# A change to a kernel

A Trainium2 kernel in raw Bass. Each change is traced through the code before it is run; then its result is given, and at the end why.

## The inputs

From the reference program:

~~~python
kernel_name = 'mk_seq_preln_d1_jaxref_r8_a2981b'
_drawn_inputs = setup_inputs
def setup_inputs(seed: int=0):
    np.random.seed(seed)
    _w = jnp.asarray
    def _L0_attn_setup():
        import jax, jax.numpy as jnp
        import numpy as np
        D_K, D_MODEL, NUM_HEADS = (64, 128, 16)
        def _xavier(key, shape):
            fan_in, fan_out = (shape[-2], shape[-1])
            limit = float(np.sqrt(6.0 / (fan_in + fan_out)))
            return jax.random.uniform(key, shape, jnp.float32, -limit, limit)
        key = jax.random.key(seed)
        kx, kq, kk, kv, ko = jax.random.split(key, 5)
        x = jax.random.normal(kx, (2, 256, D_MODEL), dtype=jnp.float32)
        w_q = _xavier(kq, (NUM_HEADS, D_MODEL, D_K))
        w_k = _xavier(kk, (NUM_HEADS, D_MODEL, D_K))
        w_v = _xavier(kv, (NUM_HEADS, D_MODEL, D_K))
        w_o = _xavier(ko, (NUM_HEADS * D_K, D_MODEL))
        return {'x': x, 'w_q': w_q, 'w_k': w_k, 'w_v': w_v, 'w_o': w_o}
    _L0_attn_in = _L0_attn_setup()
    def _L0_ffn_setup():
        import math
        import jax, jax.numpy as jnp
        import numpy as np
        B, S, D, F, E = (8, 256, 128, 512, 8)
        CAPACITY_FACTOR = 1.0
        key = jax.random.key(seed)
        k1, k2, k3, k4 = jax.random.split(key, 4)
        x = jax.random.normal(k1, (B, S, D), dtype=jnp.float32)
        Wr = jax.random.normal(k2, (D, E), dtype=jnp.float32) * (1.0 / math.sqrt(D))
        W1 = jax.random.normal(k3, (E, D, F), dtype=jnp.float32) * (1.0 / math.sqrt(D))
        W2 = jax.random.normal(k4, (E, F, D), dtype=jnp.float32) * (1.0 / math.sqrt(F))
        return {'x': x, 'Wr': Wr, 'W1': W1, 'W2': W2}
    _L0_ffn_in = _L0_ffn_setup()
    _d = {'L0_attn_x': _L0_attn_in['x'], 'L0_attn_w_q': _L0_attn_in['w_q'], 'L0_attn_w_k': _L0_attn_in['w_k'], 'L0_attn_w_v': _L0_attn_in['w_v'], 'L0_attn_w_o': _L0_attn_in['w_o'], 'L0_ffn_Wr': _L0_ffn_in['Wr'], 'L0_ffn_W1': _L0_ffn_in['W1'], 'L0_ffn_W2': _L0_ffn_in['W2']}
    _x0 = _d['L0_attn_x']
    _d['L0_attn_x'] = jax.random.normal(jax.random.fold_in(jax.random.key(seed), 1), (4, 1024, 128), dtype=_x0.dtype)
    del _x0
    return _d
def setup_inputs(seed=0):
    import zlib
    import numpy as np
    out = dict(_drawn_inputs(seed))
    spreads = {}
    factors = {}
    for name, (base, spread) in spreads.items():
        noise = np.random.default_rng([zlib.crc32(name.encode()), seed]).standard_normal(out[name].shape)
        drawn = base * np.exp(spread * noise) if base else spread * noise
        out[name] = jnp.asarray(drawn.astype(out[name].dtype))
    for name, factor in factors.items():
        out[name] = (out[name] * factor).astype(out[name].dtype)
    return out
~~~

## The kernel

This version passes the check below. Parts that the changes do not touch are left out, as marked.

~~~python
from contextlib import ExitStack
import concourse.bass as bass
from concourse import mybir
F32 = mybir.dt.float32
F32R = mybir.dt.float32r
I32 = mybir.dt.int32
U32 = mybir.dt.uint32
BF16 = mybir.dt.bfloat16
ALU = mybir.AluOpType
ACT = mybir.ActivationFunctionType
AX_X = mybir.AxisListType.X
P = 128
HALF = 512
EPS = 1e-5
OCTS = 4
def block_kernel(nc, x_in, w_q, w_k, w_v, w_o, w_r, w_1, w_2, out):
    B, S, D = x_in.shape
    H, _, DK = w_q.shape
    E, _, F = w_1.shape
    T = B * S
    TT = T // P
    QT = S // P
    KT = S // P
    HT = HALF // P
    PAIRS = B * H // 2
    HALVES = 2 * PAIRS
    HP = H // 2
    CAP = -(-T // E)
    FC = F // P
    ST = CAP // P
# ... lines 31 to 35 left out
    out_t = out.rearrange("b (n p) d -> b p n d", p=P)
# ... lines 37 to 40 left out
    W = 2 * D + 2
    slots_d = nc.dram_tensor("tokens_by_slot", (E * CAP, W), F32, kind="Internal").ap()
    out_rows = out.rearrange("b s d -> (b s) d")
    with ExitStack() as ctx:
        def sb(name, shape, dt=F32):
            return ctx.enter_context(nc.sbuf_tensor(name, shape, dt))
        def sem(name):
            return ctx.enter_context(nc.semaphore(name))
        x2 = sb("x2", [P, TT * D])
# ... lines 50 to 53 left out
        moments = sb("moments", [P, 2 * B, QT, 2])
        moment_parts = sb("moment_parts", [P, QT, 6])
        roots = sb("roots", [P, 2 * B, 3, QT])
# ... lines 57 to 82 left out
        wo = [sb(f"wo{i}", [P, D]) for i in range(2)]
# ... lines 84 to 87 left out
        acc = [sb(f"acc{i}", [P, S]) for i in range(2)]
        zr = [sb(f"zr{i}", [P, HALF]) for i in range(2)]
        zT = [sb(f"zT{i}", [P, HALF]) for i in range(2)]
        sums = sb("sums", [P, HALF])
        mxw = [sb(f"mxw{i}", [P, 2 * HT]) for i in range(2)]
        mxt = [sb(f"mxt{i}", [2 * HT, P], F32R) for i in range(2)]
        ones = sb("ones", [P, DK])
        XE = min(E, KT * S // (ST * W))
# ... lines 96 to 98 left out
        def P_tile(kt, p):
            at = (2 * kt + p) * HALF
            return ring[:, at:at + HALF]
        def P_both(kt):
            return ring[:, kt * S:(kt + 1) * S]
        ps_w = ctx.enter_context(nc.psum_tensor("ps_w", [P, 2 * S], F32))
        ps_m = [ctx.enter_context(nc.psum_tensor(f"ps_m{i}", [P, S], F32)) for i in range(2)]
        ps_s = [ps_w[:, i * HALF:(i + 1) * HALF] for i in range(3)]
        ps_z = ps_w[:, 3 * HALF:4 * HALF]
        ps_v = [[m[:, :] for m in ps_m], [ps_w[:, 0:S], ps_w[:, S:2 * S]]]
        lent_qk, lent_turn = ps_m[1][:, 0:HALF], ps_m[1][:, HALF:S]
        lent_out, lent_max = ps_m[0][:, 0:HALF], ps_m[0][:, HALF:S]
# ... lines 111 to 124 left out
        moments_ready = sem("moments_ready")
        root_ready = sem("root_ready")
# ... lines 127 to 152 left out
        sums_done = sem("sums_done")
        sums_copied = sem("sums_copied")
        z_copied = sem("z_copied")
        recip_done = sem("recip_done")
# ... lines 157 to 162 stand in the diff
        w1_loaded = sem("w1_loaded")
        w2_loaded = sem("w2_loaded")
        h2_ready = sem("h2_ready")
        sum_copied = sem("sum_copied")
# ... lines 167 to 175 left out
        index_ready = sem("index_ready")
        scattered = [sem(f"scattered{b}") for b in range(B)]
        residual_stored = sem("residual_stored")
        xe_loaded = [sem(f"xe_loaded{i}") for i in range(XE)]
        xe_turned = sem("xe_turned")
        w1_split = sem("w1_split")
# ... lines 182 to 186 left out
        down_done = sem("down_done")
        ye_ready = sem("ye_ready")
        stored = [sem(f"stored{i}") for i in range(2)]
        def h_tok(b):
            return rows[0][:, :, (b % 2) * D:(b % 2 + 1) * D]
# ... lines 192 to 198 stand in the diff
        first_q = [ps_m[1][:, 0:HALF], ps_s[0]]
# ... lines 200 to 206 stand in the diff
            for j in range(PAIRS):
                pair(j, j % 2, j // HP)
        SPLIT_IN = {0: 0}
        SPLIT_IN.update((HP * b - 2, b) for b in range(1, B))
        def early(j, ahead):
            return j + ahead if 1 <= j + ahead < B else None
        ROUTE_FROM = PAIRS - 9
        assert all(ROUTE_FROM + 2 * b >= HP * (b + 1) + 1 for b in range(1, B - 1)) and ROUTE_FROM + 2 * B <= PAIRS
# ... lines 215 to 221 stand in the diff
        def hot_of(u):
            t = part_of(u)
            return hot_b[:, t.start * E:t.stop * E]
        def steps_of(u, bank):
            nt = ROUTED[u][2]
            return [bank[:, k * QT * E:(k * QT + nt) * E].rearrange("p (t e) -> p t e", e=E) for k in range(3)]
        def known(j, *which):
            return j in which
        @block.sync
        def _(sp):
            for g in range(2):
                sp.dma_start(x2[:, g * HALF:(g + 1) * HALF].rearrange("p (n d) -> p n d", d=D),
                             x_t[0][:, g * HT:(g + 1) * HT, :]).then_inc(x_loaded[0] if g else x_first, 16)
# ... lines 235 to 280 left out
            def place(j, par, use):
# ... lines 282 to 294 left out
                sp.dma_start(keysA[par][p][lo, c].bitcast(F32),
                             qk_rest[s][DK:P, :].bitcast(F32)).then_inc(low_placed[s], 16)
                sp.dma_start(queriesB[par][p][0:DK, c].bitcast(F32),
                             qk_rest[s][0:DK, :].bitcast(F32)).then_inc(low_placed[s], 16)
            def place_max(j, par, h):
                sp.wait_ge(c_copied, 2 * j + h + 1)
                for p in range(2):
                    sp.dma_start(queriesB[par][p][DK:KC, h * HALF:(h + 1) * HALF].bitcast(F32)
                                 .rearrange("o (t q) -> o t q", q=P),
                                 mxt[h][p * HT:(p + 1) * HT, :].bitcast(F32)).then_inc(c_placed, 16)
            def pair(j, par, b):
                nxt = 1 - par
                last = known(j, LAST)
# ... lines 308 to 310 left out
                if not last:
                    if not known(j, 0):
# ... lines 313 to 316 left out
                if not last:
                    if not known(j, 0):
# ... lines 319 to 324 stand in the diff
            in_order(sp, pair)
            sp.wait_ge(scores_ready, UNITS * HALVES)
            sp.dma_start(w1_sb[:, :].rearrange("p (e f) -> p e f", e=E),
                         w_1.rearrange("e d f -> d e f")).then_inc(w1_loaded, 16)
# ... lines 329 to 338 stand in the diff
                if e >= XE:
                    sp.wait_ge(stored[(e - XE) % 2], 16 * ST * ((e - XE) // 2 + 1))
# ... lines 341 to 345 left out
        def _(pool):
# ... lines 347 to 354 left out
            for n in range(4):
                if n > 0:
                    pool.wait_ge(keys_filled, n)
                pool.memset(keysB[n // 2][n % 2][DK:KC, :].bitcast(F32), -1.0).then_inc(keys_filled, 1)
            pool.wait_ge(keys_filled, 4)
            steps = [0]
            def then(ins):
                steps[0] += 1
                ins.then_inc(root_chain, 1)
                pool.wait_ge(root_chain, steps[0])
            def inverse_root(n):
                v, y, t = (roots[:, n, k, :] for k in range(3))
                pool.wait_ge(moments_ready, 2 * n + 2)
                then(pool.tensor_scalar(v, moments[:, n, :, 1], EPS, None, ALU.add))
                then(pool.tensor_scalar(y.bitcast(I32), v.bitcast(I32), -0.5, float(0x5F3759DF), ALU.mult, ALU.add))
                for step in range(3):
                    then(pool.tensor_tensor(t, y, y, ALU.mult))
                    then(pool.tensor_tensor(t, t, v, ALU.mult))
                    then(pool.tensor_scalar(t, t, -0.5, 1.5, ALU.mult, ALU.add))
                    if step < 2:
                        then(pool.tensor_tensor(y, y, t, ALU.mult))
                then(pool.tensor_tensor(y, y, t, ALU.mult))
                then(pool.tensor_tensor(t, moments[:, n, :, 0], y, ALU.mult))
                pool.tensor_scalar(t, t, -1.0, 0.0, ALU.mult, ALU.add).then_inc(root_ready, 1)
            def residual(b):
                pool.wait_ge(h_ready, 2 * b + 2)
                at = x2[:, b * S:(b + 1) * S].rearrange("p (t d) -> p t d", d=D)
                pool.tensor_tensor(at, at, h_tok(b), ALU.add).then_inc(residual_ready, 1)
# ... lines 383 to 390 left out
            def number_rows(b):
                if b == 0:
                    pool.wait_ge(slots_cleared, 16 * (E * CAP // CLEARED))
                if b >= 2:
# ... lines 395 to 404 stand in the diff
                        out=slots_d, in_=rows[b % 2][:, t, :], in_offset=None,
                        out_offset=bass.IndirectOffsetOnAxis(ap=scatter_at[:, i:i + 1].bitcast(U32), axis=0),
                        bounds_check=E * CAP - 1, oob_is_err=False).then_inc(scattered[b], 16)
            def split_low_weights(j, par):
                pool.wait_ge(w_high_split, j - 1)
                pool.tensor_tensor(w_low[par][:, :], wst[par][:, 0:4 * DK], w_high[par][:, :].bitcast(F32),
                                   ALU.subtract).then_inc(w_low_split, 1)
            def split_low_tokens(b, g):
                pool.wait_ge(high_split, 2 * b + g + 1)
                c, at = slice(g * HALF, (g + 1) * HALF), b * S + g * HALF
                pool.tensor_tensor(h_low[:, c], hT[:, at:at + HALF], h_high[:, c].bitcast(F32),
                                   ALU.subtract).then_inc(low_split, 1)
            def add_up(j, h, kt):
                pool.wait_ge(exp_done, 2 * UNITS * j + UNITS * h + 2 * kt + 2)
                if kt == 1:
                    if not (j == 0):
                        pool.wait_ge(sums_done, 2 * j + h - 1)
                    before = P_both(0)
                else:
                    pool.wait_ge(summed, 7 * (2 * j + h) + kt - 1)
                    before = acc[h][:, :]
                pool.tensor_tensor(acc[h][:, :], before, P_both(kt), ALU.add).then_inc(summed, 1)
            def pair(j, par, b):
                for h in range(2):
                    for kt in range(1, KT - LAST_BY_PE if known(j, LAST) and h == 1 else KT):
                        if (h, kt) == (0, 4) and not known(j, LAST - 1, LAST):
                            split_low_weights(j + 2, par)
                        if j in SPLIT_IN and kt == 5:
                            split_low_tokens(SPLIT_IN[j], h)
                        if early(j, 1) is not None and (h, kt) == (1, 1):
                            inverse_root(early(j, 1))
                        if early(j, 0) is not None and (h, kt) == (0, 5):
                            residual(early(j, 0))
                        if routed(j, "a") is not None and (h, kt) == (1, 5):
# ... lines 439 to 453 stand in the diff
                    pool.wait_ge(ye_ready, e * ST + n + 1)
                    pool.indirect_dma_start(
                        out=out_rows, in_=ye[e % 2][:, n * D:(n + 1) * D], in_offset=None,
                        out_offset=bass.IndirectOffsetOnAxis(ap=xe(e)[:, n, W - 1:W].bitcast(U32), axis=0),
                        bounds_check=T - 1, oob_is_err=False).then_inc(stored[e % 2], 16)
        @block.scalar
        def _(act):
            def copy_hT(b, g):
                n = 2 * b + g
                act.wait_ge(h_turned, n + 1)
                act.activation(hT[:, n * HALF:(n + 1) * HALF], turn_bank(b, g),
                               ACT.Copy).then_inc(hT_ready, 1)
            for g in range(2):
                copy_hT(0, g)
            def copy_h2T(b, g):
                if b > 0:
                    act.wait_ge(logits_done, b)
                act.wait_ge(h2_turned, 2 * b + g + 1)
# ... lines 472 to 478 stand in the diff
            def shares(u):
                act.wait_ge(shifted, u + 1)
# ... lines 481 to 487 stand in the diff
                                         bias=roots[:, n, 2, t:t + 1], scale=roots[:, n, 1, t:t + 1])
                ins.then_inc(done, 1)
# ... lines 490 to 494 left out
            def second_norm(b, g):
                act.wait_ge(row_numbers, b + 1)
                normalise(B + b, b, g, lambda t: rows[b % 2][:, t, 0:D], h2_ready)
# ... lines 498 to 502 left out
            def cast_first(done, bank, to, c):
                act.wait_ge(qk_done, done)
                for p, r in enumerate((slice(0, DK), slice(DK, P))):
                    act.activation(to[0][p][r, c], bank[r, :], ACT.Copy).then_inc(first_cast, 1)
            def cast_qk(j, par, use):
                s = use % 2
                bank = qk_bank(j, use)
# ... lines 510 to 519 left out
            def split_high_tokens(b, g):
# ... lines 521 to 523 left out
                c, at = slice(g * HALF, (g + 1) * HALF), b * S + g * HALF
# ... lines 525 to 529 left out
            def copy_max(j, h, bank):
                act.wait_ge(c_turned, 2 * j + h + 1)
                act.activation(mxt[h][:, :], bank[0:2 * HT, 0:P], ACT.Copy).then_inc(c_copied, 1)
            def copy_z(j, h):
# ... lines 534 to 536 left out
                act.activation(zr[h][:, :], ps_z[:, :], ACT.Copy).then_inc(z_copied, 1)
            def copy_sums_out(j, h):
                act.wait_ge(sums_done, 2 * j + h + 1)
                act.wait_ge(z_ready, 2 * j + h)
                act.activation(sums[:, :], ps_s[2][:, :], ACT.Copy).then_inc(sums_copied, 1)
            def unit(j, oct, k):
                h, kt, p = oct // 2, 4 * (oct % 2) + k // 2, k % 2
                if p == 0 and not (known(j, 0) and h == 0):
                    if k == 0:
                        act.wait_ge(pv_done, 4 * j + oct - 1)
                    act.wait_ge(summed, 7 * (2 * j + h - 1) + max(kt, 1))
                act.wait_ge(scores_ready, 2 * UNITS * j + 8 * oct + k + 1)
                act.activation(P_tile(kt, p), ps_s[k % 3][:, :], ACT.Exp, scale=SCALE).then_inc(exp_done, 1)
            def pair(j, par, b):
                nxt = 1 - par
                last = known(j, LAST)
                for oct in range(OCTS):
                    if oct == 0 and not known(j, 0):
                        copy_z(j - 1, 1)
                    if oct == 1 and not known(j, 0):
# ... lines 557 to 563 stand in the diff
                    if known(j, 0) and oct == 0:
                        cast_qk(1, 1, 1)
                    elif oct < 2 and not last:
                        cast_qk(j + 1, nxt, 2 + oct)
                    if oct >= 2 and not known(j, LAST - 1, LAST):
# ... lines 569 to 605 left out
            for g in range(2):
                act.activation(first_keys[:, g * HALF:(g + 1) * HALF], first_k[g], ACT.Copy).then_inc(first_copied, 1)
            copy_max(0, 0, lent_max)
            cast_first(4, first_q[1], queriesA, second_half)
            cast_qk(1, 1, 0)
            copy_v(0, 0, 0, ps_s[2])
# ... lines 612 to 628 stand in the diff
                    act.wait_ge(up_done, FC * (e - 1))
                act.activation(xeT_high[e % 2][:, :], ps_t[e % 2], ACT.Copy).then_inc(xeT_split, 1)
            ps_t = [lent_qk, lent_turn]
            high_tokens(0)
            for e in range(E):
                if e + 1 < E:
                    high_tokens(e + 1)
                if e >= 2:
                    act.wait_ge(down_done, e - 1)
# ... lines 638 to 642 left out
        def _(dve):
            dve.memset(ident[:, :], 1.0).then_inc(dve_consts, 1)
            dve.memset(upper[:, :], 1.0).then_inc(dve_consts, 1)
            dve.memset(ones[:, :], 1.0).then_inc(dve_consts, 1)
            dve.memset(ones_b[:, :], 1.0).then_inc(dve_consts, 1)
            steps = [0]
            def then(ins):
                steps[0] += 1
                ins.then_inc(chain, 1)
                dve.wait_ge(chain, steps[0])
            def find_moments(n, b, g):
                if n > 0:
                    dve.wait_ge(moments_ready, 2 * n + g)
                for t in range(g * HT, (g + 1) * HT):
                    i = b * QT + t
                    ins = dve.bn_stats(moment_parts[:, t, :], x2[:, i * D:(i + 1) * D])
                then(ins)
                for t in range(g * HT, (g + 1) * HT):
                    ins = dve.bn_aggr(moments[:, n, t, :], moment_parts[:, t, :])
                ins.then_inc(moments_ready, 1)
# ... lines 663 to 672 stand in the diff
                    then(dve.tensor_tensor(t, t, v, ALU.mult))
                    then(dve.scalar_tensor_tensor(out=y, in0=t, scalar=1.5, in1=y, op0=ALU.add, op1=ALU.mult))
            def first_norm(g):
                for t in range(g * HT, (g + 1) * HT):
                    ins = dve.tensor_scalar(h_tok(0)[:, t, :], x2[:, t * D:(t + 1) * D], moments[:, 0, t, 0:1],
                                            roots[:, 0, 1, t:t + 1], ALU.subtract, ALU.mult)
# ... lines 679 to 685 stand in the diff
            dve.wait_ge(blank_ready, 1)
            dve.memset(blank[:, W - 1:W].bitcast(I32), T).then_inc(blank_ready, 1)
            def wide(a, nt):
                return a.rearrange("p (t o) -> p t o", o=1).to_broadcast([P, nt, E])
# ... lines 690 to 695 stand in the diff
                top, first_e = (cols[:, k, t] for k in range(2))
                dve.wait_ge(logits_done, u + 1)
                dve.wait_ge(consts, 3)
                then(dve.tensor_reduce(top, made, AX_X, ALU.max))
                dve.tensor_tensor(ex[:, t, :], made, wide(top, nt), ALU.subtract).then_inc(shifted, 1)
                then(dve.tensor_tensor(same, made, wide(top, nt), ALU.is_equal))
                then(dve.scalar_tensor_tensor(out=marked, in0=same, scalar=-float(E), in1=iota_e[:, 0:nt, :],
                                              op0=ALU.mult, op1=ALU.add))
                then(dve.tensor_reduce(first_e, marked, AX_X, ALU.min))
                dve.tensor_tensor(hot_of(u).rearrange("p (t e) -> p t e", e=E), marked, wide(first_e, nt),
                                  ALU.is_equal).then_inc(onehot_ready, 1)
            def add_totals(u):
                dve.wait_ge(onehot_ready, u + 1)
                with nc.allow_low_precision(reason="counts of at most eight tiles are exact"):
                    dve.tensor_reduce(totals[:, u, :], hot_of(u).rearrange("p (t e) -> p e t", e=E), AX_X,
                                      ALU.add).then_inc(totals_ready, 1)
            def find_slots(u, bank):
                nt, t = ROUTED[u][2], part_of(u)
                made, kept, last_step = steps_of(u, bank)
                rank, past = (last_step[:, :, k] for k in range(2))
                first_e, slot = (cols[:, k, t] for k in (1, 2))
                dve.wait_ge(ranks_done, u + 1)
                then(dve.tensor_tensor(kept, made, hot_of(u).rearrange("p (t e) -> p t e", e=E), ALU.mult))
                then(dve.tensor_reduce(rank, kept, AX_X, ALU.add))
                dve.tensor_scalar(past, rank, float(CAP), float(E * CAP), ALU.is_ge, ALU.mult)
                then(dve.scalar_tensor_tensor(out=slot, in0=first_e, scalar=float(CAP), in1=rank,
                                              op0=ALU.mult, op1=ALU.add))
                dve.scalar_tensor_tensor(out=scatter_at[:, t], in0=past, scalar=float(E * CAP), in1=slot,
                                         op0=ALU.add, op1=ALU.add).then_inc(ranks_read, 1)
            def find_shares(u):
                b, t0, nt = ROUTED[u]
                total = cols[:, 3, part_of(u)]
                dve.wait_ge(route_exp, u + 1)
                then(dve.tensor_reduce(total, ex[:, part_of(u), :], AX_X, ALU.add))
                dve.wait_ge(ranks_read, u + 1)
                dve.reciprocal(rows[b % 2][:, t0:t0 + nt, 2 * D], total).then_inc(index_ready, 1)
# ... lines 732 to 738 left out
            def low_first(cast, bank, high, rest, c):
                for p, r in enumerate((slice(0, DK), slice(DK, P))):
                    dve.wait_ge(first_cast, cast + p + 1)
                    dve.tensor_tensor(rest[p][r, c], bank[r, :], high[0][p][r, c].bitcast(F32),
                                      ALU.subtract).then_inc(first_low, 1)
            def reduce_max(v, h, qt, p, banks=0):
                dve.wait_ge(m_done[p], v + 1)
# ... lines 746 to 754 stand in the diff
            def scale_z(j, h):
                dve.wait_ge(recip_done, 4 * (2 * j + h) + 4)
# ... lines 757 to 763 stand in the diff
                at = x2[:, b * S + h * HALF:b * S + (h + 1) * HALF]
                dve.tensor_tensor(at, bank, at, ALU.add).then_inc(wo_added, 1)
            def pair(j, par, b):
                nxt = 1 - par
                first, last = known(j, 0), known(j, LAST)
                before = (j - 1) // HP
# ... lines 770 to 825 left out
            low_qk(1, 0)
            for p in (1, 0):
# ... lines 828 to 851 stand in the diff
                dve.wait_ge(xeT_split, e + 1)
                dve.tensor_tensor(xeT_low[e % 2][:, :], ps_t[e % 2], xeT_high[e % 2][:, :].bitcast(F32),
                                  ALU.subtract).then_inc(xeT_ready, 1)
            for e in range(E):
                piece = slice(e * F, (e + 1) * F)
                dve.wait_ge(w1_split, e + 1)
# ... lines 858 to 860 left out
            for e in range(E):
                if e >= 2:
                    dve.wait_ge(down_done, e - 1)
# ... lines 864 to 874 left out
        def _(pe):
            pe.wait_ge(consts, 3)
            pe.wait_ge(dve_consts, 4)
            def spin(times):
                for _ in range(times):
                    pe.matmul(ps_z[:, 0:P], ident[:, :], ident[:, :], start=True, stop=True)
            def turn_h(b, g):
                pe.wait_ge(h_ready, 2 * b + g + 1)
                for i in range(HT):
                    mm = pe.transpose(turn_bank(b, g)[:, i * P:(i + 1) * P], h_tok(b)[:, HT * g + i, :], ident[:, :])
                mm.then_inc(h_turned, 1)
            def project_qk(j, par, use, b):
                half, p = divmod(use, 2)
                w, c = slice(p * P, (p + 1) * P), slice(half * HALF, (half + 1) * HALF)
                bank = qk_bank(j, use)
                if known(j, 1):
                    pe.wait_ge(w_loaded[par], 48)
                    mm = pe.matmul(bank, wst[par][:, w], hT[:, c], start=True, stop=True)
                else:
# ... lines 894 to 897 left out
                    mm = pe.matmul(bank, w_high[par][:, w], h_high[:, c], start=False, stop=True)
                mm.then_inc(qk_done, 1)
            def project_v(j, par, half, b, bank):
                pe.wait_ge(w_loaded[par], 48 * (j // 2) + 48)
                for i in range(HT):
                    t = b * S + half * HALF + i * P
                    mm = pe.matmul(bank[:, i * P:(i + 1) * P], hT[:, t:t + P],
# ... lines 905 to 909 left out
            def max_scores(v, par, h, qt, banks=0):
# ... lines 911 to 915 left out
                for kh in range(2):
                    for p in (1, 0):
                        r = slice(p * DK, (p + 1) * DK)
                        mm = pe.matmul(ps_v[banks][p][:, kh * HALF:(kh + 1) * HALF], queriesA[par][p][r, at:at + P],
# ... lines 920 to 940 left out
            def scores(j, par, oct, k):
                h, kt, p = oct // 2, 4 * (oct % 2) + k // 2, k % 2
# ... lines 943 to 958 left out
            def values(j, par, oct):
# ... lines 960 to 962 left out
                if oct % 2 == 0 and not (known(j, 0) and oct == 0):
                    pe.wait_ge(z_copied, 2 * j + h)
                for i in range(4):
                    kt = 4 * (oct % 2) + i
                    pe.wait_ge(exp_done, 2 * UNITS * j + 8 * oct + 2 * i + 2)
                    for p in range(2):
                        mm = pe.matmul(ps_z[p * DK:(p + 1) * DK, :],
                                       V[par][:, kt * P + p * DK:kt * P + (p + 1) * DK], P_tile(kt, p),
# ... lines 971 to 982 stand in the diff
                pe.wait_ge(z_ready, 2 * j + h + 1)
                for i in range(HT):
                    mm = pe.matmul(bank[:, i * P:(i + 1) * P], zT[h][:, i * P:(i + 1) * P], wo[par][:, :],
                                   start=True, stop=True)
                mm.then_inc(wo_done, 1)
            def turn_h2(b, g):
                pe.wait_ge(h2_ready, 2 * b + g + 1)
                for i in range(HT):
                    mm = pe.transpose(turn2_bank(b, g)[:, i * P:(i + 1) * P], rows[b % 2][:, HT * g + i, 0:D], ident[:, :])
                mm.then_inc(h2_turned, 1)
            def make_logits(u, bank):
                b, t0, nt = ROUTED[u]
                pe.wait_ge(wr_loaded, 16)
                pe.wait_ge(h2T_ready, 2 * b + (t0 + nt) // HT)
                for t in range(nt):
                    mm = pe.matmul(bank[:, t * E:(t + 1) * E], h2T[:, (t0 + t) * P:(t0 + t + 1) * P], wr[:, :],
                                   start=True, stop=True)
                mm.then_inc(logits_done, 1)
            def count_ranks(u, bank):
                nt = ROUTED[u][2]
                made = steps_of(u, bank)[0]
                pe.wait_ge(onehot_ready, u + 1)
                if u > 0:
                    pe.wait_ge(totals_ready, u)
                pe.matmul(bank[:, 0:nt * E], upper[:, :], hot_of(u), start=True, stop=False, skip_group_check=True)
                for t in range(nt - 1):
                    one = hot_of(u)[:, t * E:(t + 1) * E].rearrange("p (o e) -> p o e", o=1)
                    mm = pe.matmul(made[:, t + 1:nt, :], ones_b[:, :], one.to_broadcast([P, nt - 1 - t, E]),
                                   start=False, stop=(u == 0 and t == nt - 2), skip_group_check=True)
                for w in range(u):
                    mm = pe.matmul(made, ones_b[:, :], totals[:, w:w + 1, :].to_broadcast([P, nt, E]),
                                   start=False, stop=(w == u - 1), skip_group_check=True)
                mm.then_inc(ranks_done, 1)
            def pair(j, par, b):
                nxt = 1 - par
                first, last = known(j, 0), known(j, LAST)
                next_b, second_b = (j + 1) // HP, (j + 2) // HP
                for oct in range(OCTS):
                    all_out = 16 * j + 12 + 4 * oct
# ... lines 1022 to 1028 stand in the diff
                        pe.wait_ge(maxed, all_out - 1)
                        project_qk(j + 1, nxt, 1 if first and oct == 0 else 2 + oct, next_b)
                    if oct >= 2 and not known(j, LAST - 1, LAST):
# ... lines 1032 to 1059 left out
                    if visits:
# ... lines 1061 to 1066 left out
                        if not first and oct in (1, 3):
                            pe.wait_ge(wo_added, 2 * j + oct // 2 - 1)
# ... lines 1069 to 1082 left out
                    def visit(v, second):
                        if oct == 0:
                            max_scores(v, par, 1, 2 + second)
                        elif oct < 3:
                            max_scores(v, nxt, 0, 2 * oct - 2 + second)
                        else:
# ... lines 1089 to 1094 stand in the diff
                    if oct == 2:
                        softmax_sums(j, 0)
                    if visits:
                        visit(v + 1, 1)
            spin(16)
# ... lines 1100 to 1121 left out
            project_v(0, 0, 0, 0, ps_s[2])
            project_v(0, 0, 1, 0, ps_z)
            max_scores(5, 0, 1, 1)
# ... lines 1125 to 1140 stand in the diff
                    pe.wait_ge(xeT_ready, e - 1)
                for i in range(ST):
                    mm = pe.transpose(ps_t[e % 2][:, i * P:(i + 1) * P], xe(e)[:, i, 0:D], ident[:, :])
                mm.then_inc(xe_turned, 1)
            def down(e):
                if e >= 2:
                    pe.wait_ge(ye_ready, ST * (e - 1))
                for i in range(2):
# ... lines 1149 to 1158 stand in the diff
            for e in range(E):
                if e + 1 < E:
                    turn_tokens(e + 1)
# ... lines 1162 to 1191 left out
~~~

## The check

Each version is built for the chip and then run in the instruction-level simulator with its race detector on. The run must end, and the outputs must be finite and agree with the reference within bounds. A version can fail by a data race, a semaphore race, a deadlock, NaN or inf, wrong values, a read of memory that it has not written, or a refusal by the build. The simulator fills memory that was never written with NaN and refuses most reads of bytes that still belong to an earlier tile.

## Change 1, to the kernel above

~~~diff
--- before.py
+++ after.py
@@ -157,6 +157,10 @@
         z_ready = sem("z_ready")
         wo_done = sem("wo_done")
         wo_added = sem("wo_added")
+        last_scaled = sem("last_scaled")
+        last_out = sem("last_out")
+        last_added = sem("last_added")
+        last_down = sem("last_down")
         blank_ready = sem("blank_ready")
         row_numbers = sem("row_numbers")
         slots_cleared = sem("slots_cleared")
@@ -192,7 +196,14 @@
         def turn_bank(b, g):
             return ps_s[g] if b == 0 else lent_turn
         def turn2_bank(b, g):
-            return lent_qk if (g == 1 and b == B - 1) else lent_turn
+            return ps_s[g] if b == B - 1 else lent_turn
+        def sums_bank(j, h):
+            return lent_qk if (j, h) == (LAST, 0) else ps_s[2]
+        last_banks = [lent_out, lent_max, ps_s[1], ps_s[0]]
+        def down_bank(e, st):
+            if e == E - 1:
+                return [lent_out, lent_max, ps_s[2], lent_turn][st][:, 0:P]
+            return [ps_z, lent_out][e % 2][:, st * P:(st + 1) * P]
         def qk_bank(j, use):
             return {(1, 0): ps_s[1], (1, 2): lent_turn}.get((j, use), lent_qk)
         first_k = [ps_m[0][:, g * HALF:(g + 1) * HALF] for g in range(2)]
@@ -200,7 +211,7 @@
         first_keys = ring[:, 0:S]
         first_rest_k, first_rest_q = (a[:, :].bitcast(F32R) for a in acc)
         block = ctx.enter_context(nc.Block())
-        LAST_BY_PE = 2
+        LAST_BY_PE = 4
         CLEAR_FROM, CLEARED = 3, 2 * P
         LAST = PAIRS - 1
         def in_order(engine, pair):
@@ -215,7 +226,7 @@
         def routed(j, role):
             b, odd = divmod(j - ROUTE_FROM - "abcde".index(role), 2)
             return b if odd == 0 and 0 <= b < B - 1 else None
-        ROUTED = [(b, 0, QT) for b in range(B)]
+        ROUTED = [(b, 0, QT) for b in range(B - 1)] + [(B - 1, g * HT, HT) for g in range(2)]
         def part_of(u):
             b, t0, nt = ROUTED[u]
             return slice(b * QT + t0, b * QT + t0 + nt)
@@ -319,6 +330,15 @@
                         sp.wait_ge(wo_done, 2 * j)
                         load_wo(j + 1, nxt)
                     place_max(j + 1, nxt, 0)
+                if j > HP and j % HP == 1:
+                    store_residual(j // HP - 1)
+            def store_residual(b):
+                if b < B - 1:
+                    sp.wait_ge(wo_added, 2 * HP * (b + 1))
+                else:
+                    sp.wait_ge(last_added, 4)
+                sp.dma_start(out_t[b], x2[:, b * S:(b + 1) * S].rearrange("p (n d) -> p n d", d=D)
+                             ).then_inc(residual_stored, 16)
             place_first()
             load_tokens(3)
             sp.dma_start(wr[:, :], w_r).then_inc(wr_loaded, 16)
@@ -329,10 +349,7 @@
             for c in range(FC):
                 sp.dma_start(w2_sb[:, c * E * D:(c + 1) * E * D].rearrange("p (e d) -> p e d", e=E),
                              w_2.rearrange("e (c p) d -> c p e d", p=P)[c]).then_inc(w2_loaded, 16)
-            for b in range(B):
-                sp.wait_ge(wo_added, 2 * HP * (b + 1))
-                sp.dma_start(out_t[b], x2[:, b * S:(b + 1) * S].rearrange("p (n d) -> p n d", d=D)
-                             ).then_inc(residual_stored, 16)
+            store_residual(B - 1)
             for b in range(B):
                 sp.wait_ge(scattered[b], 16 * QT)
             for e in range(E):
@@ -395,10 +412,11 @@
                     pool.wait_ge(scattered[b - 2], 16 * QT)
                 pool.iota(rows[b % 2][:, :, W - 1].bitcast(I32), pattern=[[P, QT]], base=b * S,
                           channel_multiplier=1).then_inc(row_numbers, 1)
-            def scatter(b, tiles):
+            def scatter(u, tiles):
+                b, t0, nt = ROUTED[u]
                 pool.wait_ge(row_numbers, b + 1)
-                pool.wait_ge(index_ready, b + 1)
-                pool.wait_ge(sum_copied, 2 * b + 2)
+                pool.wait_ge(index_ready, u + 1)
+                pool.wait_ge(sum_copied, 2 * b + (t0 + nt) // HT)
                 for t in tiles:
                     i = b * QT + t
                     pool.indirect_dma_start(
@@ -439,15 +457,16 @@
                             inverse_root(B + routed(j, "a"))
                         if routed(j, "b") is not None and (h, kt) == (0, 3):
                             number_rows(routed(j, "b"))
+                        if known(j, LAST) and (h, kt) == (0, 3):
+                            number_rows(B - 1)
                         if routed(j, "d") is not None and h == 1 and kt % 2 == 1:
                             scatter(routed(j, "d"), [kt // 2])
                         if routed(j, "e") is not None and h == 0 and kt % 2 == 1:
                             scatter(routed(j, "e"), [4 + kt // 2])
                         add_up(j, h, kt)
             in_order(pool, pair)
-            inverse_root(2 * B - 1)
-            number_rows(B - 1)
-            scatter(B - 1, range(QT))
+            for g in range(2):
+                scatter(B - 1 + g, range(g * HT, (g + 1) * HT))
             pool.wait_ge(residual_stored, 16 * B)
             for e in range(E):
                 for n in range(ST):
@@ -472,7 +491,7 @@
                 act.activation(h2T[:, g * HALF:(g + 1) * HALF], turn2_bank(b, g),
                                ACT.Copy).then_inc(h2T_ready, 1)
             def copy_sums(b, g):
-                act.wait_ge(h2_ready, 2 * b + 2)
+                act.wait_ge(h2_ready, 2 * b + g + 1)
                 at = b * S + g * HALF
                 act.activation(rows[b % 2][:, g * QT // 2:(g + 1) * QT // 2, D:2 * D],
                                x2[:, at:at + HALF].rearrange("p (t d) -> p t d", d=D), ACT.Copy).then_inc(sum_copied, 1)
@@ -481,7 +500,7 @@
                 e = ex[:, part_of(u), :]
                 act.activation(e, e, ACT.Exp).then_inc(route_exp, 1)
             def normalise(n, b, g, tile, done):
-                act.wait_ge(root_ready, n)
+                act.wait_ge(root_ready, n + g if n == 2 * B - 1 else n)
                 for t in range(g * HT, (g + 1) * HT):
                     i = b * QT + t
                     ins = act.activation(tile(t), x2[:, i * D:(i + 1) * D], ACT.Identity,
@@ -557,7 +576,7 @@
                         copy_sums_out(j - 1, 1)
                     if oct == 2:
                         copy_z(j, 0)
-                    if oct == 3:
+                    if oct == 3 and not last:
                         copy_sums_out(j, 0)
                     for k in range(3):
                         unit(j, oct, k)
@@ -612,17 +631,21 @@
             copy_v(0, 0, 1, ps_z)
             in_order(act, pair)
             copy_z(LAST, 1)
-            for g in range(2):
-                second_norm(B - 1, g)
-            for g in range(2):
-                copy_h2T(B - 1, g)
-            for g in range(2):
-                copy_sums(B - 1, g)
+            def split_high_w1(experts):
+                act.wait_ge(w1_loaded, 16)
+                for e in experts:
+                    piece = slice(e * F, (e + 1) * F)
+                    act.activation(w1_high[:, piece], w1_sb[:, piece], ACT.Copy).then_inc(w1_split, 1)
+            second_norm(B - 1, 0)
+            copy_h2T(B - 1, 0)
+            copy_sums(B - 1, 0)
+            split_high_w1(range(E // 2))
+            second_norm(B - 1, 1)
             shares(B - 1)
-            act.wait_ge(w1_loaded, 16)
-            for e in range(E):
-                piece = slice(e * F, (e + 1) * F)
-                act.activation(w1_high[:, piece], w1_sb[:, piece], ACT.Copy).then_inc(w1_split, 1)
+            copy_h2T(B - 1, 1)
+            copy_sums(B - 1, 1)
+            shares(B)
+            split_high_w1(range(E // 2, E))
             def high_tokens(e):
                 act.wait_ge(xe_turned, e + 1)
                 if e >= 2:
@@ -663,10 +686,10 @@
             def first_moments(b, g):
                 dve.wait_ge(x_first if (b, g) == (0, 0) else x_loaded[b], 16)
                 find_moments(b, b, g)
-            def inverse_root():
-                v, y, t = (roots[:, 0, k, :] for k in range(3))
-                dve.wait_ge(moments_ready, 2)
-                then(dve.tensor_scalar(v, moments[:, 0, :, 1], EPS, None, ALU.add))
+            def inverse_root(n, c):
+                v, y, t = (roots[:, n, k, c] for k in range(3))
+                dve.wait_ge(moments_ready, 2 * n + -(-c.stop // HT))
+                then(dve.tensor_scalar(v, moments[:, n, c, 1], EPS, None, ALU.add))
                 then(dve.tensor_scalar(y.bitcast(I32), v.bitcast(I32), -0.5, float(0x5F3759DF), ALU.mult, ALU.add))
                 for _ in range(3):
                     then(dve.scalar_tensor_tensor(out=t, in0=y, scalar=-0.5, in1=y, op0=ALU.mult, op1=ALU.mult))
@@ -679,7 +702,7 @@
                 ins.then_inc(h_ready, 1)
             for g in range(2):
                 first_moments(0, g)
-            inverse_root()
+            inverse_root(0, slice(0, QT))
             for g in range(2):
                 first_norm(g)
             dve.memset(blank[:, :], 0.0).then_inc(blank_ready, 1)
@@ -690,6 +713,11 @@
             def second_moments(b, g):
                 dve.wait_ge(wo_added, 2 * HP * (b + 1))
                 find_moments(B + b, b, g)
+            def last_root(g):
+                n, c = 2 * B - 1, slice(g * HT, (g + 1) * HT)
+                inverse_root(n, c)
+                dve.scalar_tensor_tensor(out=roots[:, n, 2, c], in0=moments[:, n, c, 0], scalar=-1.0,
+                                         in1=roots[:, n, 1, c], op0=ALU.mult, op1=ALU.mult).then_inc(root_ready, 1)
             def choose(u, bank):
                 nt, t = ROUTED[u][2], part_of(u)
                 made, same, marked = steps_of(u, bank)
@@ -746,9 +774,10 @@
                 dve.tensor_reduce(mxw[h][:, p * HT + qt:p * HT + qt + 1], ps_v[banks][p], AX_X, ALU.max).then_inc(maxed, 1)
             def recip(j, h, quarter):
                 c = slice(quarter * P, (quarter + 1) * P)
-                if known(j, LAST) and h == 1:
-                    dve.wait_ge(sums_done, HALVES)
-                    dve.reciprocal(ps_s[2][:, c], ps_s[2][:, c]).then_inc(recip_done, 1)
+                if known(j, LAST):
+                    dve.wait_ge(sums_done, 2 * j + h + 1)
+                    at = sums_bank(j, h)[:, c]
+                    dve.reciprocal(at, at).then_inc(recip_done, 1)
                 else:
                     dve.wait_ge(sums_copied, 2 * j + h + 1)
                     dve.reciprocal(sums[:, c], sums[:, c]).then_inc(recip_done, 1)
@@ -757,7 +786,7 @@
                 dve.wait_ge(z_copied, 2 * j + h + 1)
                 if not known(j, 0):
                     dve.wait_ge(wo_done, 2 * j + h - 1)
-                by = ps_s[2] if known(j, LAST) and h == 1 else sums
+                by = sums_bank(j, h) if known(j, LAST) else sums
                 dve.tensor_tensor(zT[h][:, :], by[:, :], zr[h][:, :], ALU.mult).then_inc(z_ready, 1)
             def add_out(j, h, b, bank):
                 dve.wait_ge(wo_done, 2 * j + h + 1)
@@ -828,24 +857,53 @@
                 reduce_max(4, 1, 0, p)
             in_order(dve, pair)
             scale_z(LAST, 0)
-            add_out(LAST, 0, B - 1, lent_out)
-            for quarter in range(4):
+            add_out(LAST, 0, B - 1, lent_max)
+            dve.wait_ge(wo_added, 2 * PAIRS - 1)
+            find_moments(2 * B - 1, B - 1, 0)
+            last_root(0)
+            def scale_last(quarter):
+                c = slice(quarter * P, (quarter + 1) * P)
                 recip(LAST, 1, quarter)
-            scale_z(LAST, 1)
-            add_out(LAST, 1, B - 1, lent_qk)
-            for g in range(2):
-                second_moments(B - 1, g)
+                dve.wait_ge(recip_done, 4 * (HALVES - 1) + quarter + 1)
+                if quarter == 0:
+                    dve.wait_ge(z_copied, HALVES)
+                    dve.wait_ge(wo_done, HALVES - 2)
+                dve.tensor_tensor(zT[1][:, c], ps_s[2][:, c], zr[1][:, c], ALU.mult).then_inc(last_scaled, 1)
+            def add_last(quarter):
+                at = x2[:, T - HALF + quarter * P:T - HALF + (quarter + 1) * P]
+                dve.wait_ge(last_out, quarter + 1)
+                dve.tensor_tensor(at, last_banks[quarter][:, 0:P], at, ALU.add).then_inc(last_added, 1)
+                dve.wait_ge(last_added, quarter + 1)
+                return dve.bn_stats(moment_parts[:, HT + quarter, :], at)
+            scale_last(0)
+            scale_last(1)
+            add_last(0)
+            scale_last(2)
+            add_last(1)
+            scale_last(3)
+            add_last(2)
+            then(add_last(3))
+            for t in range(HT, QT):
+                ins = dve.bn_aggr(moments[:, 2 * B - 1, t, :], moment_parts[:, t, :])
+            ins.then_inc(moments_ready, 1)
+            last_root(1)
             choose(B - 1, lent_turn)
+            add_totals(B - 1)
             find_slots(B - 1, lent_turn)
             find_shares(B - 1)
+            choose(B, lent_qk)
+            find_slots(B, lent_qk)
+            find_shares(B)
             ps_t = [lent_qk, lent_turn]
-            ps_d = [ps_z[:, :], lent_out]
             def finish(e):
-                dve.wait_ge(down_done, e + 1)
+                if e < E - 1:
+                    dve.wait_ge(down_done, e + 1)
                 if e >= 2:
                     dve.wait_ge(stored[e % 2], 16 * ST * (e // 2))
                 for n in range(ST):
-                    dve.scalar_tensor_tensor(out=ye[e % 2][:, n * D:(n + 1) * D], in0=ps_d[e % 2][:, n * D:(n + 1) * D],
+                    if e == E - 1:
+                        dve.wait_ge(last_down, n + 1)
+                    dve.scalar_tensor_tensor(out=ye[e % 2][:, n * D:(n + 1) * D], in0=down_bank(e, n),
                                              scalar=xe(e)[:, n, 2 * D:2 * D + 1], in1=xe(e)[:, n, D:2 * D],
                                              op0=ALU.mult, op1=ALU.add).then_inc(ye_ready, 1)
             def low_tokens(e):
@@ -971,12 +1029,15 @@
                                        start=(kt == 0), stop=(kt == KT - 1))
                 mm.then_inc(pv_done, 1)
             def softmax_sums(j, h, by_pe=0):
+                bank = sums_bank(j, h)
+                for kt in range(KT - by_pe, KT):
+                    for p in range(2):
+                        pe.matmul(bank[p * DK:(p + 1) * DK, :], ones[:, :], P_tile(kt, p),
+                                  start=(kt == KT - by_pe), stop=False)
                 pe.wait_ge(summed, 7 * (2 * j + h) + 7 - by_pe)
                 for p in range(2):
-                    parts = [acc[h][:, p * HALF:(p + 1) * HALF]] + [P_tile(kt, p) for kt in range(KT - by_pe, KT)]
-                    for i, part in enumerate(parts):
-                        mm = pe.matmul(ps_s[2][p * DK:(p + 1) * DK, :], ones[:, :], part,
-                                       start=(i == 0), stop=(i == len(parts) - 1))
+                    mm = pe.matmul(bank[p * DK:(p + 1) * DK, :], ones[:, :], acc[h][:, p * HALF:(p + 1) * HALF],
+                                   start=(by_pe == 0), stop=True)
                 mm.then_inc(sums_done, 1)
             def project_out(j, par, h, bank):
                 pe.wait_ge(wo_loaded[par], 16 * (j // 2) + 16)
@@ -1022,7 +1083,7 @@
                     turn = (early(j, 0), oct - 1) if early(j, 0) is not None and oct in (1, 2) else None
                     c = routed(j, "c")
                     for k in range(3):
-                        if k == 2 and (oct == 3 or oct == 1 and not first):
+                        if k == 2 and (oct == 3 and not last or oct == 1 and not first):
                             pe.wait_ge(sums_copied, 2 * j + (oct - 1) // 2)
                         scores(j, par, oct, k)
                     if not last and oct < 2:
@@ -1089,6 +1150,8 @@
                             max_scores(v, nxt, 1, second)
                     if visits:
                         visit(v, 0)
+                    if last and oct == 3:
+                        project_out(LAST, 1, 0, lent_max)
                     values(j, par, oct)
                     if oct == 0 and not first:
                         softmax_sums(j - 1, 1)
@@ -1125,16 +1188,25 @@
             pe.wait_ge(v_copied, 2)
             pe.wait_ge(first_low, 4)
             in_order(pe, pair)
-            project_out(LAST, 1, 0, lent_out)
             softmax_sums(LAST, 1, LAST_BY_PE)
-            project_out(LAST, 1, 1, lent_qk)
-            pe.wait_ge(wo_added, 2 * PAIRS)
-            for g in range(2):
-                turn_h2(B - 1, g)
+            def project_last(quarter):
+                c = slice(quarter * P, (quarter + 1) * P)
+                pe.wait_ge(wo_added, 2 * PAIRS - 1)
+                pe.wait_ge(last_scaled, quarter + 1)
+                pe.matmul(last_banks[quarter][:, 0:P], zT[1][:, c], wo[1][:, :], start=True,
+                          stop=True).then_inc(last_out, 1)
+            turn_h2(B - 1, 0)
+            project_last(0)
             make_logits(B - 1, lent_turn)
+            for quarter in range(1, 4):
+                project_last(quarter)
+            pe.wait_ge(last_added, 3)
+            turn_h2(B - 1, 1)
             count_ranks(B - 1, lent_turn)
+            make_logits(B, lent_qk)
+            count_ranks(B, lent_qk)
+            spin(40)
             ps_t = [lent_qk, lent_turn]
-            ps_d = [ps_z[:, :], lent_out]
             def turn_tokens(e):
                 pe.wait_ge(xe_loaded[e % XE], 16 * (e // XE + 1))
                 if e >= 2:
@@ -1149,10 +1221,13 @@
                     pe.wait_ge(relu_done[i], FC // 2 * (e + 1))
                 for st in range(ST):
                     for c in range(FC):
-                        mm = pe.matmul(ps_d[e % 2][:, st * P:(st + 1) * P],
+                        mm = pe.matmul(down_bank(e, st),
                                        rT[e % 2][:, c * HALF + st * P:c * HALF + (st + 1) * P],
                                        w2_sb[:, (c * E + e) * D:(c * E + e + 1) * D], start=(c == 0), stop=(c == FC - 1))
-                mm.then_inc(down_done, 1)
+                    if e == E - 1:
+                        mm.then_inc(last_down, 1)
+                if e < E - 1:
+                    mm.then_inc(down_done, 1)
             pe.wait_ge(w1_ready, E)
             pe.wait_ge(w2_loaded, 16 * FC)
             turn_tokens(0)
~~~

### Trace

1. The hunks in order.
- Four semaphores are added: `last_scaled`, `last_out`, `last_added`, `last_down`.
- `turn2_bank(B-1,g)` becomes `ps_s[g]`. `sums_bank`, `last_banks` and `down_bank` are new.
- `LAST_BY_PE` goes from 2 to 4. `ROUTED` gets five units, the last two of 4 tiles each.
- SP stores residuals of batches 0..2 inside `pair`, and batch 3 on `last_added`.
- Pool: `scatter` goes by unit, `number_rows(3)` moves to pair 31, and the root of n=7 is dropped.
- ACT: waits go per half, `copy_sums_out(31,0)` is gone, and `w1` is split in two parts around the tail.
- DVE: `inverse_root(n,c)`, `last_root`, PSUM reciprocals for both halves of the last pair, a quartered tail, and `finish` by bank.
- PE: the `softmax_sums` order, an early `project_out`, `project_last`, a two-unit router, and `last_down`.

2. Constants: B=4, S=1024, HP=8, PAIRS=32, LAST=31, HALVES=64, QT=8, HT=4, ST=4, FC=4. `x2` has 4096 columns.

3. Softmax sums of (31,1). Does the accumulator hold the right tiles? Pool runs kt in `range(1, 4)`, so `acc[1]` = tiles 0..3 and `summed` reaches 7*63+3. PE waits for `7*63+7-4`, the same number. PE adds tiles 4..7 itself. They were written, because `values` waited for each `exp_done`. The two p outputs are partitions 0..63 and 64..127, in different quadrants, so each `start` clears only its own bits. The acc matmul has start=False and accumulates. With by_pe=0 the first loop is empty and start is True.

4. Pool jobs at h=1, kt≥4 are now skipped in pair 31. Is one lost? ROUTE_FROM is 23; role "a" falls at 23, 25, 27, "d" at 26, 28, 30, and "e" at 27, 29, 31 with h=0. Nothing at j=31 needs h=1.

5. Sums of (31,0) go to `lent_qk` at oct 2. A maximum of this pair could still be read there, but the oct-2 scores need the h=1 maxima; the exact waits inside `scores` are left out. DVE waits `sums_done` 63, inverts in place, and `scale_z` waits `recip_done` 252. The dropped `copy_sums_out(31,0)` had as waiters the k==2 guard, now `oct == 3 and not last`, and `recip`, now on `sums_done`. Both are changed together.

6. Does `project_out(LAST, 1, 0, lent_max)` before `values(31,3)` deadlock? It needs `z_ready` 63. `scale_z(31,0)` follows the DVE pair and needs `z_copied` 63, which ACT issues at oct 2, and sums issued by PE at oct 2. Neither needs `values(31,3)`. No cycle in the printed lines; part of the DVE pair is left out.

7. Roots. `moments_ready` stands at 14 after n=6; `find_moments(7,3,0)` waits 14 and gives 15; `inverse_root(7, 0:4)` waits 14+1; the last aggregation gives 16 and c.stop=8 waits 16. `last_root` puts -mean*y in plane 2 after y's `then`. `root_ready`: Pool makes 6, DVE 7 and 8; ACT waits 7+g. Can DVE's increment meet ACT's earlier wait for 6? DVE's tail waits for ACT copies of pair 31, which follow that wait on ACT's queue. The increments are ordered.

8. Quarters. `scale_last(0)` waits `z_copied` 64 and `wo_done` 62, the latter freeing `zT[1]` from (30,1). `recip_done` is 252+q+1. `project_last` waits `wo_added` 63, which frees `lent_max` after (31,0), and `last_scaled` q+1. Bank by bank: quarter 3 writes `ps_s[0]`, which holds the turned first half. Is it read first? `make_logits(3)` stands between and waits `h2T_ready` 6+1=7, ACT's copy out of it. Quarter 2 uses `ps_s[1]`; `turn_h2(3,1)` follows `last_added` 3. DVE and PE never share a bank there.

9. Each `add_last` waits for its own addition before `bn_stats` reads it. The same-engine read after write has the semaphore the Trainium skill's VectorE page demands. `moment_parts` rows 4..7 were last read by n=6, whose completion was waited on at 14.

10. Tail cycle? DVE: root 7, then scales 0 and 1, then `last_out` 1. PE: `turn_h2(3,0)` needs ACT's `second_norm(3,0)`, which needs root 7, then project 0. PE logits need ACT's copy. ACT's split needs `w1_loaded`, which SP issues before `store_residual(3)`. ACT's second norm needs root 8, from DVE after `last_added` 4; PE issues all quarters before waiting on `h2_ready` 8. ACT's `shares(3)` needs `choose(3)`, whose logits were made earlier. `copy_h2T(3,1)` needs `h2_turned` 8, issued before `count_ranks(3)`. `make_logits(4)` waits 8. `count_ranks(4)` waits `totals_ready` 4, from `add_totals(3)`. Everything advances.

11. Router of five units. Unit 4 adds `totals` 0..3. The declaration of `totals` is left out, so its fourth row is not checkable here. With nt=4 the broadcasts are 3, 2, 1 tiles. `find_slots(3)` uses `lent_turn` while PE writes `lent_qk`: different banks.

12. Scatter. Unit 3 waits `index_ready` 4 and `sum_copied` 7; unit 4 waits 5 and 8. Tiles 0..3 and 4..7 match. `number_rows(3)` waits `scattered[1]`, completed by tiles issued at pair 29, before `rows[1]` is overwritten. Later share writes touch tiles 4..7 only.

13. Early residual stores: at j=9, 17, 25 the waits are 16, 32, 48, all satisfiable from pairs 8, 16, 24; those `x2` columns are final. The last waits `last_added` 4, whose chain contains `wo_added` 63. Pool needs the full total of 64 before storing into `out`.

14. The early `w1_high` write depends on what memory it holds; the declaration is left out. It still follows `w1_loaded`, after all scores.

15. Expert 7's banks. `lent_out` was drained by `finish(5)`: `ye_ready` 24. `lent_turn` held the turned tokens, read before `xeT_ready` 8 that `up` must need (its wait is left out). Any up bank is free after both `relu_done` waits. `down_done` stops at 7, and printed waits ask at most 6. `finish(7)` reads bank n while PE writes bank n+1, so there is no PSUM collision. `spin(40)` touches `ps_z` after `z_copied` 64, reached through `last_scaled`.

16. Nothing printed fails. The riskiest new access is quarter 3 into `ps_s[0]`, closed by the `h2T_ready` wait in `make_logits`. What remains is in left-out declarations (`totals`, `w1_high`) and pair bodies. The forecast is a pass.

Verdict before the run: it passes the check (chance of passing: 84 in 100).

### Result

The version passed the check. It also gave the right result on a Trainium2 chip.

## Why change 1 passed

A near version failed with a data race:

~~~text
PsumBankConflict: PSUM bank conflict (core 0): PE WRITE(ps_m0) and the earlier DVE READ(ps_m0) both use PSUM bank 4, partitions 0-31, and nothing orders them: the earlier instruction is DVE instruction #1222 and engine PE is only synchronized with DVE instructions through #1221.
Prior Instruction I-10263 : DVE TensorTensor wait:S[last_out]>=1 out=[dt.float32@x2_set+3584:[[4096, 128], [1, 128]]] in=[dt.float32@ps_m0_set:[[1024, 128], [1, 128]], dt.float32@x2_set+3584:[[4096, 128], [1, 128]]] op=AluOpType.add  update:S[last_added]++1
[cut]
~~~

From that version to this one (the hunks that bear on the fault; 4 others are left out):

~~~diff
--- before.py
+++ after.py
@@ -200,4 +200,9 @@
         def sums_bank(j, h):
             return lent_qk if (j, h) == (LAST, 0) else ps_s[2]
+        last_banks = [lent_out, lent_max, ps_s[1], ps_s[0]]
+        def down_bank(e, st):
+            if e == E - 1:
+                return [lent_out, lent_max, ps_s[2], lent_turn][st][:, 0:P]
+            return [ps_z, lent_out][e % 2][:, st * P:(st + 1) * P]
         def qk_bank(j, use):
             return {(1, 0): ps_s[1], (1, 2): lent_turn}.get((j, use), lent_qk)
@@ -866,8 +871,7 @@
                 dve.tensor_tensor(zT[1][:, c], ps_s[2][:, c], zr[1][:, c], ALU.mult).then_inc(last_scaled, 1)
             def add_last(quarter):
-                c = slice(quarter * P, (quarter + 1) * P)
                 at = x2[:, T - HALF + quarter * P:T - HALF + (quarter + 1) * P]
                 dve.wait_ge(last_out, quarter + 1)
-                dve.tensor_tensor(at, lent_out[:, c], at, ALU.add).then_inc(last_added, 1)
+                dve.tensor_tensor(at, last_banks[quarter][:, 0:P], at, ALU.add).then_inc(last_added, 1)
                 dve.wait_ge(last_added, quarter + 1)
                 return dve.bn_stats(moment_parts[:, HT + quarter, :], at)
@@ -1189,8 +1192,8 @@
             def project_last(quarter):
                 c = slice(quarter * P, (quarter + 1) * P)
-                if quarter == 0:
-                    pe.wait_ge(wo_added, 2 * PAIRS - 2)
+                pe.wait_ge(wo_added, 2 * PAIRS - 1)
                 pe.wait_ge(last_scaled, quarter + 1)
-                pe.matmul(lent_out[:, c], zT[1][:, c], wo[1][:, :], start=True, stop=True).then_inc(last_out, 1)
+                pe.matmul(last_banks[quarter][:, 0:P], zT[1][:, c], wo[1][:, :], start=True,
+                          stop=True).then_inc(last_out, 1)
             turn_h2(B - 1, 0)
             project_last(0)
@@ -1198,4 +1201,5 @@
             for quarter in range(1, 4):
                 project_last(quarter)
+            pe.wait_ge(last_added, 3)
             turn_h2(B - 1, 1)
             count_ranks(B - 1, lent_turn)
~~~

The easiest place to break is the quartered tail of the last pair, where PE may write one quarter while DVE still reads another. `last_banks = [lent_out, lent_max, ps_s[1], ps_s[0]]` gives each quarter its own PSUM bank.

The near version wrote `lent_out[:, c]` for all four. Its message names DVE's add waiting on `last_out` 1, reading columns 0..127 of `ps_m0` in bank 4. PE knew DVE only through #1221, one short of #1222. The PE write is not printed in full. It is likely `project_last(1)`: its `last_scaled` 2 comes from `scale_last(1)`, issued just before `add_last(0)`, so nothing orders it after that read. Disjoint columns do not help; the Trainium skill's PSUM page says a collision goes by bank and 32-partition quadrant.

Reusing the new banks is ordered too. `pe.wait_ge(wo_added, 2 * PAIRS - 1)` covers the read of `lent_max`. `h2T_ready` 7 in `make_logits` precedes quarter 3 in `ps_s[0]`. `pe.wait_ge(last_added, 3)` precedes `turn_h2(B - 1, 1)` into `ps_s[1]`.

The trace in hindsight. The forecast was right. Step 8 decided it: it follows the quarters through their banks and cites `wo_added` 63, `h2T_ready` 7 and `last_added` 3. It does not spell out that `project_last(1)` is free to run during `add_last(0)`, the overlap the near version failed on.

Step 15 is false in "printed waits ask at most 6": `finish(6)` waits `down_done` 7. PE increments it for experts 0 to 6, seven times, so the wait is met.

Steps 5, 6, 11, 14 and 15 lean on left-out lines: score waits, the DVE pair body, `totals`, `w1_high` and the wait in `up`. The pass settles these doubts for the check, and the correct chip run found no harm from them.

To carry over. When a PSUM result is split into pieces so that PE writes one while DVE reads another, check that concurrent pieces lie in different banks or quadrants, or that a semaphore orders each write after the read. Then check each borrowed bank's previous reader.
